# A change to a kernel

A Trainium2 kernel in raw Bass. Each change is traced through the code before it is run; then its result is given, and at the end why.

## The inputs

From the reference program:

~~~python
kernel_name = 'mk_seq_preln_d1_jaxref_r8_45c972'
~~~

The reference program's inputs, by name, type and shape:

~~~text
L0_attn_x: float32 [32, 256, 128]
L0_attn_Wq: float32 [4, 128, 128]
L0_attn_bq: float32 [4, 128]
L0_attn_Wk: float32 [4, 128, 128]
L0_attn_bk: float32 [4, 128]
L0_attn_Wv: float32 [4, 128, 128]
L0_attn_bv: float32 [4, 128]
L0_attn_Wo: float32 [4, 128, 128]
L0_attn_bo: float32 [4, 128]
L0_attn_u_bias: float32 [4, 16, 8]
L0_attn_W1: float32 [4, 512, 128]
L0_attn_b1: float32 [4, 512]
L0_attn_W2: float32 [4, 128, 512]
L0_attn_b2: float32 [4, 128]
L0_attn_ln1_w: float32 [4, 128]
L0_attn_ln1_b: float32 [4, 128]
L0_attn_ln2_w: float32 [4, 128]
L0_attn_ln2_b: float32 [4, 128]
L0_ffn_router_w: float32 [16, 128]
L0_ffn_correction_bias: float32 [16]
L0_ffn_gate_w: float32 [16, 128, 32]
L0_ffn_up_w: float32 [16, 128, 32]
L0_ffn_down_w: float32 [16, 32, 128]
L0_ffn_shared_gate_w: float32 [256, 128]
L0_ffn_shared_up_w: float32 [256, 128]
L0_ffn_shared_down_w: float32 [128, 256]
~~~

## The kernel

This version passes the check below. Parts that the changes do not touch are left out, as marked.

~~~python
from contextlib import ExitStack
from dataclasses import dataclass
import numpy as np
import concourse.bass as bass
from concourse import mybir
F32 = mybir.dt.float32
F32R = mybir.dt.float32r
BF16 = mybir.dt.bfloat16
ALU = mybir.AluOpType
ACT = mybir.ActivationFunctionType
AX_X = mybir.AxisListType.X
B, S, D = 32, 256, 128
# ... lines 13 to 45 left out
NT = B * T
GU = E * EH + HS
GT = 4
# ... lines 49 to 61 left out
def at_least(eng, sem, value):
    if not isinstance(value, int) or value > 0:
        eng.wait_ge(sem, value)
# ... lines 65 to 130 left out
def early_parts(nc, ctx):
# ... lines 132 to 135 left out
    return Early(
        w_in=sb("w_in", [128, 2 * GU]), w_router=sb("w_router", [128, E]),
        bias_rows=sb("bias_rows", [128, E]), eye=sb("eeye", [128, 128]), x0=sb("x0", [128, GT, D]),
        stats=sb("estats", [128, GT, 6]), mv=sb("emv", [128, GT, 2]), ve=sb("eve", [128, GT]),
        rstd=sb("erstd", [128, GT]), xn=sb("exn", [128, GT, D]),
# ... lines 141 to 143 left out
def layers_program(nc, a, h_all, ex):
    with ExitStack() as ctx:
# ... lines 146 to 149 left out
        bank = ctx.enter_context(nc.psum_tensor("bank", [128, 8, 512], F32))
        w_qkv = sb("w_qkv", [128, LAYERS, 3 * D])
        w_now = sb("w_now", [128, 2, 2, 2 * D], F32R)
        w_o = sb("w_o", [128, LAYERS, D])
        w_1 = sb("w_1", [128, DI])
        w_1_parts = sb("w_1_parts", [128, 2, DI], F32R)
        w_2 = sb("w_2", [128, LAYERS, FC, D])
        b_v = sb("b_v", [128, LAYERS, D])
        b_o = sb("b_o", [128, LAYERS, D])
        b_2 = sb("b_2", [128, LAYERS, D])
# ... lines 160 to 174 left out
        xn1 = sb("xn1", [128, T, D])
# ... lines 176 to 182 left out
        v_tok = sb("v_tok", [128, VR, T, D])
# ... lines 184 to 196 left out
        ctx_tok = sb("ctx_tok", [128, T * D])
# ... lines 198 to 202 left out
        xn2 = sb("xn2", [128, T, D])
# ... lines 204 to 290 left out
        def live(n):
            return 0 <= n < N
# ... lines 293 to 296 left out
        def _(sp):
# ... lines 298 to 300 left out
            def on_all(name):
                return a[name].rearrange("(o l) n -> o l n", o=1).broadcast_to([128, LAYERS, D])
# ... lines 303 to 325 left out
                    sp.dma_start(w_2[:, ly], a["w_2"].rearrange("l (c p) n -> p l c n", p=128)[:, ly]
                                 ).then_inc(later_landed if ly == 0 else w_rest_landed, 16)
                if s >= 1 and s % 3 == 1 and 3 + s // 3 < len(X_STARTS):
                    rows_of_x(3 + s // 3)
                if s in (12, 14, 17):
                    ly = 1 + (12, 14, 17).index(s)
                    sp.dma_start(w_qkv[:, ly], a["w_qkv"][ly]).then_inc(w_rest_landed, 16)
            def experts_early():
                sp.dma_start(ex.w_in[:], a["w_in"]).then_inc(ex.landed, 16)
                sp.dma_start(ex.w_router[:], a["router"]).then_inc(ex.landed, 16)
                sp.dma_start(ex.bias_rows[:], a["correction"].rearrange("(o e) -> o e", o=1).broadcast_to([128, E])
                             ).then_inc(ex.landed, 16)
                sp.dma_start(ex.eye[:], a["c_eye"]).then_inc(ex.landed, 16)
                sp.dma_start(ex.x0[:].rearrange("p (b t) d -> p b t d", b=GT // T), x_tiles[:, 0:GT // T]
                             ).then_inc(ex.landed, 16)
            def exchange(n):
                sp.wait_ge(cosines_used, n + 1)
                at_least(sp, rot_ready, n)
                for c in range(4):
                    o = 32 * (c ^ 1)
                    sp.dma_start(turn_x[32 * c:32 * c + 32], turn_c[o:o + 32]).then_inc(turn_landed, 16)
            def content(n):
                r = n % RING
                sp.wait_ge(stack_cleared, RING)
                sp.wait_ge(keys_placed, min(n + 1, RING))
                sp.wait_ge(qk_rest, n + 1)
                at_least(sp, scoresT_done[A_LAST], n - RING + 1)
                for c in range(NP):
                    sp.dma_start(qstack[c:128:LANE, r].bitcast(F32), base[:, PARTS_Q[c], 0].bitcast(F32)
                                 ).then_inc(stack_landed[r], 16)
                    sp.dma_start(kstack[c:128:LANE, r].bitcast(F32), base[:, PARTS_K[c], 1].bitcast(F32)
                                 ).then_inc(stack_landed[r], 16)
            def turned_content(n):
                r = n % RING
                sp.wait_ge(rot_rest, n + 1)
                for c in range(NP):
                    sp.dma_start(qstack[NP + c:128:LANE, r].bitcast(F32), base[:, PARTS_Q[c], 2].bitcast(F32)
                                 ).then_inc(rot_landed[r], 16)
            def maxima(n):
                r = n % RING
                sp.wait_ge(maxrows_ready, n + 1)
                for i in range(2):
                    sp.dma_start(qstack[MROW + i:128:ROWS, r].bitcast(F32), maxrows[i * H:(i + 1) * H, :].bitcast(F32)
                                 ).then_inc(maxrows_landed, 16)
            def experts_second():
                sp.wait_ge(cosines_used, N)
                sp.dma_start(turn[:].rearrange("p b (t d) -> p b t d", t=T), x_tiles[:, GT // T:2 * GT // T]
                             ).then_inc(ex.second_landed, 16)
            for s in SLOTS:
                if live(s - 1):
                    turned_content(s - 1)
                if live(s - 3):
                    maxima(s - 3)
                if live(s):
                    content(s)
                if live(s):
                    exchange(s)
                loads_behind(s)
                if s == N - B // 2:
                    experts_early()
                if s == N + 1:
                    experts_second()
                if s > 0 and s % B == B // 2 and layer(s) + 1 < LAYERS:
                    sp.wait_ge(w1_split, 2 * (layer(s) + 1))
                    sp.dma_start(w_1[:], a["w_1"][layer(s) + 1]).then_inc(w1_landed, 16)
        @block.tensor
        def _(pe):
            def f1(n):
                pe.wait_ge(xn1_ready, 2 * (n + 1))
                bank_left(pe, (live(n - 4), exp_done[0], n - 3))
                for t in range(T):
                    last = pe.transpose(bank[:, F1_BANK, t * 128:(t + 1) * 128], xn1[:, t], eye)
                last.then_inc(xn1_turned, 1)
            def f2(n):
                p = layer(n) % 2
                x = [xn1T_parts[:, p] for p in range(2)]
                def w(i):
                    return [w_now[:, p, part, i * D:(i + 1) * D] for part in range(2)]
                pe.wait_ge(xn1_low, n + 1)
                pe.wait_ge(weights_now, layer(n) + 1)
                bank_left(pe, (live(n - 2), max_done[1], n - 1), (live(n - 1), cosines_used, n))
                product_of_parts(pe, bank[:, QK_BANK, 0:S], w(0), x)
                product_of_parts(pe, bank[:, QK_BANK, S:2 * S], w(1), x).then_inc(qk_done, 1)
            def values(n):
                pe.wait_ge(xn1T_ready, n + 1)
                bank_left(pe, (live(n - 4), exp_done[2], n - 3))
                for t in range(T):
                    last = pe.matmul(bank[:, V_BANK, t * D:(t + 1) * D], xn1T[:, t * 128:(t + 1) * 128],
                                     w_qkv[:, layer(n), 2 * D:3 * D], start=True, stop=True)
                last.then_inc(v_done, 1)
            def m_mask(k, half):
                heads = 4 if k < 2 else 2
                for b in range(TILES):
                    rows = slice(b * ROWS, (b + 1) * ROWS)
                    v = bank[:, M_BANK[k] + b, :].rearrange("p (h k) -> p h k", h=heads)
                    c = (0 if k < 2 else 128) + half * 64
                    pe.matmul(v[:, :, c:c + 64], pick_half[rows, half], mask_half[rows, half, 0:heads],
                              start=(half == 0), stop=True, skip_group_check=True)
            def m_masks(n, k):
                if k == 0:
                    bank_left(pe, (live(n), max_done[4], n + 1))
                    bank_left(pe, (live(n - 3), h1_ready, n - 2), (live(n), max_done[4], n + 1))
                elif k == 1:
                    bank_left(pe, (live(n - 5), h2_ready, n - 4))
                    bank_left(pe, (live(n - 4), xn2T_ready, n - 3), (live(n + 1), cosines_used, n + 2))
                elif k == 2:
                    bank_left(pe, (live(n - 2), exp_done[0], n - 1))
                    bank_left(pe, (live(n + 2), xn1T_ready, n + 3), (live(n - 2), exp_done[0], n - 1))
                elif k == 3:
                    bank_left(pe, (live(n), max_done[2], n + 1))
                elif k == 4:
# ... lines 437 to 543 left out
            def b2(n):
                pe.wait_ge(ctx_ready, n + 1)
                bank_left(pe, (live(n + 1), exp_done[3], n + 2), (live(n - 1), h1_ready, n))
                for t in range(T):
                    last = pe.transpose(bank[:, CTX_BANK, t * 128:(t + 1) * 128], ctx_tok[:, t * D:(t + 1) * D], eye)
# ... lines 549 to 670 left out
        def _(act):
# ... lines 672 to 704 left out
            def load_table(count, function):
                at_least(act, tables_loaded, count)
                act.activation(table_probe[:], expo[:, 0:1], function).then_inc(tables_loaded, 1)
            def gelu(n):
                if n == 0:
                    act.wait_ge(later_landed, 16 * LATER_DMAS)
                for c in range(FC):
                    act.wait_ge(up_done[c // 2], n + 1)
                    if c == 0:
                        at_least(act, down_done, n)
                    act.activation(hidden[:, c], bank[:, UP_BANK[c // 2], (c % 2) * S:(c % 2 + 1) * S], ACT.Gelu,
                                   bias=b_1[:, layer(n), c:c + 1]).then_inc(gelu_done, 1)
            def place_keys(r):
                act.copy(kstack[:, r], keys_f.unsqueeze(1).broadcast_to([128, PLACES, S])).then_inc(keys_placed, 1)
            act.wait_ge(keys_landed, 16)
            place_keys(0)
            place_keys(1)
            act.wait_ge(first_landed, 32)
            act.wait_ge(expo_filled, 1)
            for s in SLOTS:
                if live(s):
                    xn1T_out(s)
                if live(s - 5):
                    ctxT_out(s - 5)
                if live(s - 6):
                    xn2T_out(s - 6)
                if live(s - 4):
                    exp_round(s - 4, 1)
                if live(s - 4):
                    exp_round(s - 4, 4)
                if live(s - 4):
                    exp_round(s - 4, 2)
                if s == 0:
                    act.wait_ge(consts_landed, 16 * CONST_DMAS)
                if live(s):
                    split_first(s)
                if s in (0, 1):
                    place_keys(2 + s)
                if s == 2:
                    act.wait_ge(keys_placed, RING)
                    act.wait_ge(consts_cast, 4)
                if live(s - 6):
                    load_table(2 * (s - 6), ACT.Gelu)
                    gelu(s - 6)
                    load_table(2 * (s - 6) + 1, ACT.Exp)
                if live(s - 4):
                    context_copy(s - 4)
                if live(s - 3):
                    exp_round(s - 3, 5)
                if live(s - 3):
                    exp_round(s - 3, 0)
                if live(s - 3):
                    exp_round(s - 3, 3)
        @block.vector
        def _(dve):
            dve.memset(expo[:], -0.5).then_inc(expo_filled, 1)
            for r in (2, 3):
                dve.memset(qstack[:, r].bitcast(F32), 0.0).then_inc(stack_cleared, 1)
            def cast_masks(i):
                tile = (mask_half, maskT_half)[i]
                dve.tensor_copy(tile[:], later_f[:, i].unsqueeze(2).broadcast_to([128, 2, 4, 64])
                                ).then_inc(consts_cast, 1)
            def normalize_in(n):
                for t in range(T):
                    tile = h_all[:, n, t]
                    last = dve.tensor_scalar(tile, tile, mv1[:, t, 0:1], rstd1[:, T + t:T + t + 1],
                                             ALU.subtract, ALU.mult)
                last.then_inc(ln0_done, 1)
            def norm_stats(stats, mv, stats_sem, mv_sem, n):
                for t in range(T):
                    last = dve.bn_stats(stats[:, t], h_all[:, n % B, t])
                last.then_inc(stats_sem, 1)
                dve.wait_ge(stats_sem, n + 1)
                for t in range(T):
                    last = dve.bn_aggr(mv[:, t], stats[:, t])
                last.then_inc(mv_sem, 1)
            def norm_apply(xn, mv, rstd, rstd_sem, used_sem, xn_sem, n):
                dve.wait_ge(rstd_sem, n + 1)
                at_least(dve, used_sem, n)
                for t in range(T):
                    dve.tensor_scalar(xn[:, t], h_all[:, n % B, t], mv[:, t, 0:1], rstd[:, t:t + 1],
                                      ALU.subtract, ALU.mult).then_inc(xn_sem, 1)
            def stats_1(n):
                if n < B:
                    dve.wait_ge(x_landed[sum(start <= n for start in X_STARTS) - 1], 16)
                at_least(dve, h2_ready, n - B + 1)
                norm_stats(stats1, mv1, stats1_done, mv1_ready, n)
            def apply_1(n):
                norm_apply(xn1, mv1, rstd1, rstd1_ready, xn1_turned, xn1_ready, n)
            def stats_2(n):
                dve.wait_ge(h1_ready, n + 1)
                norm_stats(stats2, mv2, stats2_done, mv2_ready, n)
            def apply_2(n):
                norm_apply(xn2, mv2, rstd2, rstd2_ready, xn2_turned, xn2_ready, n)
            def turn_cosines(n):
                dve.wait_ge(qk_first, n + 1)
                at_least(dve, turn_landed, 64 * n)
                dve.scalar_tensor_tensor(turn_c[:], bank[:, QK_BANK, 0:S], b_cols[:, layer(n), 2:3], turn[:, 1],
                                         ALU.add, ALU.mult).then_inc(cosines_used, 1)
            def turn_sines(n):
                dve.wait_ge(qk_first, n + 1)
                at_least(dve, rot_ready, n)
                dve.scalar_tensor_tensor(turn_s[:], bank[:, QK_BANK, 0:S], b_cols[:, layer(n), 2:3], turn[:, 0],
                                         ALU.add, ALU.mult).then_inc(sines_used, 1)
            def v_out(n):
                dve.wait_ge(v_done, n + 1)
                at_least(dve, vpad_ready, n - VR + 1)
                dve.tensor_tensor(v_tok[:, n % VR], bank[:, V_BANK, 0:S].rearrange("p (t c) -> p t c", t=T),
                                  b_v[:, layer(n)].unsqueeze(1).broadcast_to([128, T, D]), ALU.add
                                  ).then_inc(v_ready, 1)
            def split_rest(n):
                dve.wait_ge(qk_first, n + 1)
                for src in range(2):
                    last = dve.scalar_tensor_tensor(base[:, 1, src], bank[:, QK_BANK, src * S:(src + 1) * S],
                                                    b_cols[:, layer(n), src:src + 1],
                                                    base[:, 0, src].bitcast(F32), ALU.add, ALU.subtract)
# ... lines 821 to 843 left out
                dve.wait_ge(context_turned, n + 1)
                v = bank[:, TURN_BANK, :].rearrange("p (h w) -> p h w", w=HW)
                dve.reciprocal(rsum[:], v[:, :, HD]).then_inc(rsum_ready, 1)
                dve.wait_ge(rsum_ready, n + 1)
                at_least(dve, ctx_turned, n)
                dve.tensor_tensor(ctx_tok[:].rearrange("p (h w) -> p h w", w=HD), v[:, :, 0:HD],
                                  rsum[:].unsqueeze(2).broadcast_to([128, T * H, HD]), ALU.mult
                                  ).then_inc(ctx_ready, 1)
            def resid_1(n):
                h = h_all[:, n % B].rearrange("p t c -> p (t c)")
                dve.wait_ge(bo_added, n + 1)
                dve.wait_ge(proj_done, n + 1)
                dve.tensor_tensor(h, bank[:, PROJ_BANK, 0:S], h, ALU.add).then_inc(h1_ready, 1)
            def experts_stats():
                h = h_all[:, 0:2].rearrange("p b t d -> p (b t) d")
                dve.wait_ge(ex.landed, 16 * EX_DMAS)
                dve.wait_ge(h2_ready, N - B + 2)
                dve.tensor_tensor(h, ex.x0[:], h, ALU.add).then_inc(ex.x1_ready, 1)
                dve.wait_ge(ex.x1_ready, 1)
                for t in range(GT):
                    last = dve.bn_stats(ex.stats[:, t], h_all[:, t // 2, t % 2])
                last.then_inc(ex.stats_done, 1)
                dve.wait_ge(ex.stats_done, 1)
                for t in range(GT):
                    last = dve.bn_aggr(ex.mv[:, t], ex.stats[:, t])
                last.then_inc(ex.mv_ready, 1)
            def experts_stats_second():
                h = h_all[:, 2:4].rearrange("p b t d -> p (b t) d")
                dve.wait_ge(ex.second_landed, 16)
                dve.wait_ge(h2_ready, N - B + 4)
                dve.tensor_tensor(h, turn[:].rearrange("p b (t d) -> p (b t) d", t=T), h, ALU.add).then_inc(ex.x1_ready, 1)
                dve.wait_ge(ex.x1_ready, 2)
                for t in range(GT):
                    last = dve.bn_stats(ex.stats[:, t], h_all[:, 2 + t // 2, t % 2])
                last.then_inc(ex.stats_done, 1)
                dve.wait_ge(ex.stats_done, 2)
                dve.wait_ge(ex.xn_ready, 1)
                for t in range(GT):
                    last = dve.bn_aggr(ex.mv[:, t], ex.stats[:, t])
                last.then_inc(ex.mv_ready, 1)
            def experts_norm():
                dve.wait_ge(ex.rstd_ready, 1)
                for t in range(GT):
                    last = dve.tensor_scalar(ex.xn[:, t], h_all[:, t // 2, t % 2], ex.mv[:, t, 0:1],
                                             ex.rstd[:, t:t + 1], ALU.subtract, ALU.mult)
                last.then_inc(ex.xn_ready, 1)
            def resid_2(n):
                h = h_all[:, n % B].rearrange("p t c -> p (t c)")
                dve.wait_ge(b2_added, n + 1)
                dve.wait_ge(down_done, n + 1)
                dve.tensor_tensor(h, bank[:, DOWN_BANK, 0:S], h, ALU.add).then_inc(h2_ready, 1)
            for s in SLOTS:
                if live(s + 1):
                    stats_1(s + 1)
                if live(s - 2):
                    max_round(s - 2, 2)
                if live(s - 2):
                    max_round(s - 2, 1)
                if live(s - 2):
                    max_round(s - 2, 4)
                if live(s):
                    v_out(s)
                if live(s - 2):
                    max_round(s - 2, 3)
                if live(s):
                    turn_sines(s)
                if live(s - 5):
                    resid_1(s - 5)
                if live(s):
                    split_rest(s)
                if live(s):
                    turn_cosines(s)
                if live(s + 1):
                    apply_1(s + 1)
                if s == -1:
                    dve.wait_ge(halves_landed, 16)
                    dve.tensor_copy(pick_half[:], picks_f).then_inc(consts_cast, 1)
                    cast_masks(0)
                    cast_masks(1)
                    dve.wait_ge(consts_landed, 16 * CONST_DMAS)
                    dve.tensor_tensor(b_cols[:, :, 2:3], b_cols[:, :, 2:3], u_cols[:], ALU.add).then_inc(consts_cast, 1)
                    dve.wait_ge(consts_cast, 4)
                if live(s + 1) and s + 1 < B:
                    normalize_in(s + 1)
                if live(s - 5):
                    stats_2(s - 5)
                if live(s - 2):
                    max_round(s - 2, 0)
                if live(s - 1):
                    max_round(s - 1, 5)
                if live(s - 2):
                    max_parts(s - 2)
                if live(s - 5):
                    apply_2(s - 5)
                if live(s - 4):
                    divide(s - 4)
                if live(s - 2):
                    maxrows_out(s - 2)
                if live(s - 6):
                    resid_2(s - 6)
                if s == N + 3:
                    experts_stats()
                if s == N + 4:
                    experts_norm()
                    experts_stats_second()
        @block.gpsimd
        def _(pool):
            def power_in(n):
                pool.wait_ge(mv1_ready, n + 1)
                pool.tensor_scalar(ve1[:, T:2 * T], mv1[:, :, 1], EPS_IN, None, ALU.add)
                pool.tensor_scalar(ve1[:, 0:T], mv1[:, :, 1], 1 + EPS_LAYER, EPS_LAYER * EPS_IN, ALU.mult, ALU.add
# ... lines 955 to 958 left out
            def power(ve, mv, rstd, mv_sem, ve_sem, rstd_sem, n):
                pool.wait_ge(mv_sem, n + 1)
                pool.tensor_scalar(ve[:, 0:T], mv[:, :, 1], EPS_LAYER, None, ALU.add).then_inc(ve_sem, 1)
                pool.wait_ge(ve_sem, n + 1)
                pool.tensor_tensor(rstd[:, 0:T], ve[:, 0:T], expo[:, 0:T], ALU.pow).then_inc(rstd_sem, 1)
            def split_qkv(ly):
# ... lines 965 to 967 left out
                w, high = w_qkv[:, ly, 0:2 * D], w_now[:, ly % 2, 0]
# ... lines 969 to 994 left out
            def turned(n):
# ... lines 996 to 998 left out
                pool.tensor_tensor(rotated[:], turn_s[:], turn_x[:], ALU.add).then_inc(rot_ready, 1)
# ... lines 1000 to 1014 left out
            def add_row(n, rows, landed, dmas, read_sem, value, added_sem):
# ... lines 1016 to 1021 left out
                pool.tensor_tensor(h, h, rows[:, layer(n)].unsqueeze(1).broadcast_to([128, T, D]), ALU.add
                                   ).then_inc(added_sem, 1)
            def clear_stack(r):
                pool.memset(qstack[:, r].bitcast(F32), 0.0).then_inc(stack_cleared, 1)
# ... lines 1026 to 1031 left out
            clear_stack(0)
            clear_stack(1)
# ... lines 1034 to 1037 left out
            for s in SLOTS:
# ... lines 1039 to 1046 left out
                if s in (N + 4, N + 5):
                    g = s - N - 3
                    pool.wait_ge(ex.mv_ready, g)
                    pool.tensor_scalar(ex.ve[:], ex.mv[:, :, 1], 1e-5, None, ALU.add).then_inc(ex.ve_ready, 1)
# ... lines 1051 to 1071 left out
def experts_program(nc, a, h_all, out, ex):
    with ExitStack() as ctx:
# ... lines 1074 to 1077 left out
        bank = ctx.enter_context(nc.psum_tensor("ebank", [128, 8, 512], F32))
        NG = NT // GT
# ... lines 1080 to 1084 left out
        w_down = sb("w_down", [128, GU // 128, D])
        expo = sb("eexpo", [128, GT])
        xin = sb("xin", [128, 2, GT, D])
# ... lines 1088 to 1113 left out
        hT = sb("hT", [128, GU // 128, 128])
        ot = sb("ot", [128, 2, GT, D])
# ... lines 1116 to 1120 left out
        xT_ready = sem("exT_ready")
        weights_split = sem("weights_split")
        xT_high = sem("xT_high")
        xT_low = sem("xT_low")
        logits_done = sem("logits_done")
        score_ready = sem("score_ready")
        route = sem("route")
        route_end = sem("route_end")
        combine_ready = sem("combine_ready")
        in_done = sem("in_done")
        table_probe = sb("etable_probe", [128, 1])
        etables_loaded = sem("etables_loaded")
        gate_ready = sem("gate_ready")
        act_ready = sem("act_ready")
        hw_ready = sem("hw_ready")
        h_turned = sem("h_turned")
        hT_ready = sem("hT_ready")
        down_done = sem("edown_done")
        out_ready = sem("out_ready")
        out_landed = [sem(f"out_landed{i}") for i in range(2)]
        h_groups = h_all[:].rearrange("p b t d -> p (b t) d").rearrange("p (q t) d -> p q t d", t=GT)
        h_tiles = h_all[:].rearrange("p b t d -> p (b t) d")
        x_groups = a["x"].rearrange("b (t p) d -> (b t) p d", p=128).rearrange("(q t) p d -> q p t d", t=GT)
        out_groups = out.rearrange("b (t p) d -> (b t) p d", p=128).rearrange("(q t) p d -> q p t d", t=GT)
        ROUTE, GROUP_LINKS = 17, 10
        def live(n):
            return not isinstance(n, int) or 0 <= n < NG
        def live_tile(n):
            return not isinstance(n, int) or 0 <= n < NT
        def slots(eng, slot):
            for q in range(-2, NG + 1):
                slot(q, q % 2)
        block = ctx.enter_context(nc.Block())
        @block.sync
        def _(sp):
            sp.dma_start(w_down[:], a["w_down"].rearrange("(c p) n -> p c n", p=128)).then_inc(weights_landed, 16)
            def load(q, v):
                if live(q):
                    wait_alone(sp, x1_ready, q - 1, apart_sp)
                    sp.dma_start(xin[:, v % 2], x_groups[q]).then_inc(xin_landed[v % 2], 16)
            def slot(q, v):
                if not (isinstance(q, int) and q < -1):
                    load(q + 3, v + 3)
                if live(q - 1):
                    wait_alone(sp, out_ready, GT * q, apart_sp)
                    sp.dma_start(out_groups[q - 1], ot[:, (v - 1) % 2]).then_inc(out_landed[(v - 1) % 2], 16)
            slots(sp, slot)
            for r in range(2):
                sp.wait_ge(out_landed[r], 16 * (NG // 2))
        @block.tensor
        def _(pe):
            pe.wait_ge(ex.landed, 16 * EX_DMAS)
# ... lines 1173 to 1185 stand in the diff
                last.then_inc(logits_done, 1)
            def product(n, v, u, i):
                if i == 0:
                    at_least(pe, act_ready, n - 1)
                if n == 0 and i == 0:
                    pe.wait_ge(weights_split, 2)
                if u == 0 and i == 0:
                    pe.wait_ge(xT_low, n // GT + 1)
                last = product_of_parts(pe, bank[:, 3 * (u % 2) + i, :],
                                        [xT_parts[:, v % 2, p, u] for p in range(2)],
                                        [w_in_parts[:, p, i * 512:(i + 1) * 512] for p in range(2)])
                if i == 2:
                    last.then_inc(in_done, 1)
            def h_turn(n, u, half):
                if half == 0:
                    pe.wait_ge(hw_ready, n + 1)
                    at_least(pe, hT_ready, 2 * n)
                else:
                    pe.wait_ge(hT_ready, 2 * n + 1)
                for i in range(3):
                    c = 3 * half + i
                    src = hw[:, u % 2, c * 128:(c + 1) * 128] if c < E * EH // 128 else \
                        act_all[:, u % 2, c * 128:(c + 1) * 128]
                    last = pe.transpose(bank[:, 7, i * 128:(i + 1) * 128], src, eye[:])
                last.then_inc(h_turned, 1)
            def down(n):
                pe.wait_ge(hT_ready, 2 * (n + 1))
# ... lines 1213 to 1222 stand in the diff
                for u in range(GT):
                    n = GT * q + u
                    if live(q):
                        product(n, v, u, 0)
                    if u == 0 and live(q + 1):
                        x_turn(q + 1)
                    if u == 1 and live(q + 1):
                        router(q + 1, v + 1)
                    if live_tile(n - 2):
                        h_turn(n - 2, u, 0)
                    if live(q):
                        product(n, v, u, 1)
                    if live_tile(n - 2):
                        h_turn(n - 2, u, 1)
                    if live(q):
                        product(n, v, u, 2)
                    if live_tile(n - 2):
                        down(n - 2)
            slots(pe, slot)
        @block.scalar
        def _(act):
            def half_out(n, half):
                act.wait_ge(h_turned, 2 * n + half + 1)
                if half == 0:
                    at_least(act, down_done, n)
                act.copy(hT[:, 3 * half:3 * half + 3].rearrange("p c n -> p (c n)"), bank[:, 7, 0:384]
                         ).then_inc(hT_ready, 1)
            def load_table(count, function):
                at_least(act, etables_loaded, count)
                act.activation(table_probe[:], expo[:, 0:1], function).then_inc(etables_loaded, 1)
            act.wait_ge(filled, 1)
            def slot(q, v):
                for u in range(GT):
                    n = GT * q + u
                    if live_tile(n - 1):
                        act.wait_ge(in_done, n)
                        at_least(act, act_ready, n - 2)
                        b = 3 * ((u - 1) % 2)
                        act.activation(gate_act[:, (u - 1) % 2],
                                       bank[:, b:b + 3].rearrange("p b c -> p (b c)")[:, 0:GU], ACT.Silu
                                       ).then_inc(gate_ready, 1)
                    if u == 1 and live(q + 1):
                        load_table(2 * (q + 1), ACT.Sigmoid)
                    if live_tile(n - 2):
                        half_out(n - 2, 0)
                    if u == 1 and live(q + 1):
                        act.wait_ge(logits_done, q + 2)
# ... lines 1270 to 1276 stand in the diff
                        act.copy(xT[:, (v + 1) % 2].rearrange("p t c -> p (t c)"), bank[:, 6, :]
# ... lines 1278 to 1283 stand in the diff
            slots(act, slot)
        @block.vector
        def _(dve):
            dve.memset(expo[:], -0.5)
            dve.memset(gs[:, :, 0:6], HIGH)
            dve.memset(gs[:, :, 10:14], LOW)
            dve.memset(grep[:], HIGH)
            dve.memset(cand[:, :, E:E + 4], HIGH)
            dve.memset(crep[:], HIGH).then_inc(filled, 1)
            dve.wait_ge(filled, 1)
            dve.wait_ge(ex.landed, 16 * EX_DMAS)
            dve.tensor_copy(w_in_parts[:, 0], w_in[:]).then_inc(weights_split, 1)
            dve.wait_ge(weights_split, 1)
            dve.tensor_tensor(w_in_parts[:, 1], w_in[:], w_in_parts[:, 0].bitcast(F32), ALU.subtract
                              ).then_inc(weights_split, 1)
            def residual(q, v):
                dve.wait_ge(xin_landed[v % 2], 16 * (q // 2))
                h = h_groups[:, q]
                dve.tensor_tensor(h, xin[:, v % 2], h, ALU.add).then_inc(x1_ready, 1)
                wait_alone(dve, x1_ready, q + 1, apart_dve)
                for t in range(GT):
                    last = dve.bn_stats(stats[:, t], h_groups[:, q, t])
                last.then_inc(stats_done, 1)
                wait_alone(dve, stats_done, q + 1, apart_dve)
                for t in range(GT):
                    last = dve.bn_aggr(mv[:, t], stats[:, t])
                last.then_inc(mv_ready, 1)
            def norm(q):
                dve.wait_ge(rstd_ready, q + 1)
                at_least(dve, xn_turned, q)
                for t in range(GT):
                    last = dve.tensor_scalar(xn[:, t], h_groups[:, q, t], mv[:, t, 0:1], rstd[:, t:t + 1],
                                             ALU.subtract, ALU.mult)
                last.then_inc(xn_ready, 1)
            step = [0]
            def link(q, ins):
                step[0] += 1
                ins.then_inc(route, 1)
                wait_alone(dve, route, ROUTE * q + step[0], apart_dve)
            def routing_groups_1(q):
                step[0] = 0
                dve.wait_ge(score_ready, q + 1)
                link(q, dve.tensor_tensor(biased[:], score[:], bias_rows[:].unsqueeze(1).broadcast_to([128, GT, E]),
                                          ALU.add))
                v = biased[:].rearrange("p t (g a b) -> p (t g) a b", g=G, a=2)
                dve.tensor_tensor(larger[:], v[:, :, 0], v[:, :, 1], ALU.max)
                link(q, dve.tensor_tensor(smaller[:], v[:, :, 0], v[:, :, 1], ALU.min))
                dve.tensor_tensor(tops[:, 0], larger[:, :, 0], larger[:, :, 1], ALU.max)
                dve.tensor_tensor(tops[:, 1], larger[:, :, 0], larger[:, :, 1], ALU.min)
                link(q, dve.tensor_tensor(tops[:, 2], smaller[:, :, 0], smaller[:, :, 1], ALU.max))
                link(q, dve.tensor_tensor(tops[:, 1], tops[:, 1], tops[:, 2], ALU.max))
                link(q, dve.tensor_tensor(gs[:, :, 6:10], tops[:, 0].rearrange("p (t g) -> p t g", g=G),
                                          tops[:, 1].rearrange("p (t g) -> p t g", g=G), ALU.add))
                for t in range(GT):
                    last = dve.max(gtop[:, t], gs[:, t, 6:14])
                link(q, last)
                link(q, dve.tensor_copy(grep[:, :, 0:2], gtop[:, :, 0:2]))
            def routing_groups_2(q):
                for t in range(GT):
                    last = dve.match_replace(gout[:, t], grep[:, t], gs[:, t, 0:10], LOW)
                link(q, last)
                link(q, dve.tensor_tensor(kept[:], gout[:, :, 6:10], gs[:, :, 6:10], ALU.is_equal))
                link(q, dve.tensor_scalar(pen[:], kept[:], LOW, None, ALU.mult))
                assert step[0] == GROUP_LINKS, step[0]
            def routing_experts(q, v):
                step[0] = GROUP_LINKS
                link(q, dve.tensor_tensor(cand[:, :, 0:E].rearrange("p t (g k) -> p t g k", g=G),
                                          biased[:].rearrange("p t (g k) -> p t g k", g=G),
                                          pen[:].unsqueeze(3).broadcast_to([128, GT, G, E // G]), ALU.add))
                for t in range(GT):
                    last = dve.max(ctop[:, t], cand[:, t, 0:E])
                link(q, last)
                link(q, dve.tensor_copy(crep[:, :, 0:4], ctop[:, :, 0:4]))
                for t in range(GT):
                    last = dve.match_replace(cout[:, t], crep[:, t], cand[:, t], LOW / 2)
                link(q, last)
                link(q, dve.tensor_tensor(chosen[:], cout[:, :, 0:E], cand[:, :, 0:E], ALU.not_equal))
                link(q, dve.tensor_tensor(wsel[:], chosen[:], score[:], ALU.mult))
                link(q, dve.tensor_reduce(wsum[:], wsel[:], AX_X, ALU.add))
                assert step[0] == ROUTE, step[0]
                dve.tensor_scalar(wsum1[:], wsum[:], 1e-20, None, ALU.add).then_inc(route_end, 1)
                dve.wait_ge(route_end, 2 * q + 1)
                dve.reciprocal(winv[:], wsum1[:]).then_inc(route_end, 1)
                dve.wait_ge(route_end, 2 * q + 2)
                at_least(dve, hw_ready, GT * (q - 1))
                dve.tensor_tensor(combine[:, v % 2], wsel[:], winv[:].unsqueeze(2).broadcast_to([128, GT, E]),
                                  ALU.mult).then_inc(combine_ready, 1)
            def gating(n, u):
                g = bank[:, 3 * (u % 2):3 * (u % 2) + 3].rearrange("p b c -> p (b c)")
                at_least(dve, h_turned, 2 * (n - 1))
                at_least(dve, hw_ready, n - 1)
                dve.wait_ge(gate_ready, n + 1)
                dve.tensor_tensor(act_all[:, u % 2], g[:, GU:2 * GU], gate_act[:, u % 2], ALU.mult
                                  ).then_inc(act_ready, 1)
            def result(n, v, u):
# ... lines 1379 to 1385 stand in the diff
                    if live_tile(n - 3):
                        result(n - 3, v if u == 3 else v - 1, (u - 3) % GT)
                    if live_tile(n - 1):
                        gating(n - 1, u - 1)
                    if u == 0 and live(q):
                        routing_experts(q, v)
                    if u == 1 and live(q + 2) and q + 2 > 1:
                        residual(q + 2, v + 2)
                    if u == 2 and live(q + 1):
                        routing_groups_1(q + 1)
                    if u == 3 and live(q + 1):
                        routing_groups_2(q + 1)
                    if u == 3 and live(q + 2) and q + 2 > 1:
                        norm(q + 2)
            norm(1)
            slots(dve, slot)
        @block.gpsimd
        def _(pool):
            pool.wait_ge(filled, 1)
            def slot(q, v):
                for u in range(GT):
                    n = GT * q + u - 1
                    if u == 2 and live(q + 2) and q + 2 > 1:
                        wait_alone(pool, mv_ready, q + 3, apart_pool)
                        pool.tensor_scalar(ve[:], mv[:, :, 1], 1e-5, None, ALU.add).then_inc(ve_ready, 1)
                        pool.wait_ge(ve_ready, q + 3)
                        pool.tensor_tensor(rstd[:], ve[:], expo[:], ALU.pow).then_inc(rstd_ready, 1)
                    if u == 1 and live(q + 1):
                        pool.wait_ge(xT_high, q + 2)
                        at_least(pool, in_done, GT * q)
                        p = (v + 1) % 2
                        pool.tensor_tensor(xT_parts[:, p, 1], xT[:, p], xT_parts[:, p, 0].bitcast(F32),
                                           ALU.subtract).then_inc(xT_low, 1)
                    if live_tile(n):
                        c = combine[:, (v if u > 0 else v - 1) % 2, (u - 1) % GT]
                        if u == 1:
                            pool.wait_ge(combine_ready, q + 1)
                        pool.wait_ge(act_ready, n + 1)
                        at_least(pool, h_turned, 2 * (n - 1))
                        pool.tensor_tensor(hw[:, (u - 1) % 2].rearrange("p (e h) -> p e h", e=E),
                                           act_all[:, (u - 1) % 2, 0:E * EH].rearrange("p (e h) -> p e h", e=E),
                                           c.unsqueeze(2).broadcast_to([128, E, EH]), ALU.mult).then_inc(hw_ready, 1)
            slots(pool, slot)
def kernel(**inputs):
    import concourse.bacc as bacc
    from concourse.bass_utils import run_bass_kernel_spmd
    def i(name):
        return np.asarray(inputs[name])
    heads = np.empty((TILES, PLACES), np.int64)
    for hd in range(H):
        half, c, j = hd // 8, hd % 8 // 2, hd % 2
        heads[c % TILES, (2 * half + j) * 2 + c // TILES] = hd
    feature = (heads[:, None, :] * HD + np.arange(HD)[None, :, None]).reshape(D)
    wq, bq, u = i("L0_attn_Wq"), i("L0_attn_bq"), i("L0_attn_u_bias").reshape(LAYERS, D)
    arrays = {
        "x": i("L0_attn_x"),
        "w_qkv": np.concatenate([wq[:, feature], i("L0_attn_Wk")[:, feature], i("L0_attn_Wv")],
                                axis=1).transpose(0, 2, 1),
        "b_cols": np.stack([bq[:, feature], i("L0_attn_bk")[:, feature], bq[:, feature]], axis=1).reshape(LAYERS * 3, D).T,
# ... lines 1445 to 1452 left out
        "ln_cols": np.stack([i("L0_attn_ln1_w"), i("L0_attn_ln1_b"), i("L0_attn_ln2_w"), i("L0_attn_ln2_b")],
                            axis=1).reshape(LAYERS * 4, D).T,
        "router": i("L0_ffn_router_w").T,
        "correction": i("L0_ffn_correction_bias"),
        "w_in": np.concatenate([i("L0_ffn_gate_w").transpose(1, 0, 2).reshape(D, E * EH),
                                i("L0_ffn_shared_gate_w").T,
                                i("L0_ffn_up_w").transpose(1, 0, 2).reshape(D, E * EH),
                                i("L0_ffn_shared_up_w").T], axis=1),
        "w_down": np.concatenate([i("L0_ffn_down_w").reshape(E * EH, D), i("L0_ffn_shared_down_w").T], axis=0),
# ... lines 1462 to 1467 left out
    out = nc.dram_tensor("out", (B, S, D), F32, kind="ExternalOutput").ap()
    with nc.sbuf_tensor("h_all", [128, B, T, D], F32) as h_all:
# ... lines 1470 to 1475 left out
~~~

## The check

Each version is built for the chip and then run in the instruction-level simulator with its race detector on. The run must end, and the outputs must be finite and agree with the reference within bounds. A version can fail by a data race, a semaphore race, a deadlock, NaN or inf, wrong values, a read of memory that it has not written, or a refusal by the build. The simulator fills memory that was never written with NaN and refuses most reads of bytes that still belong to an earlier tile.

## Change 1, to the kernel above

~~~diff
--- before.py
+++ after.py
@@ -1173,13 +1173,11 @@
             def x_turn(q):
                 pe.wait_ge(xn_ready, q + 1)
                 at_least(pe, score_ready, q)
-                at_least(pe, out_ready, GT * (q - 1) - 2)
                 for t in range(GT):
                     last = pe.transpose(bank[:, 6, t * 128:(t + 1) * 128], xn[:, t], eye[:])
                 last.then_inc(xn_turned, 1)
             def router(q, v):
                 pe.wait_ge(xT_ready, q + 1)
-                at_least(pe, out_ready, GT * (q - 1) - 1)
                 for t in range(GT):
                     last = pe.matmul(bank[:, 6, t * E:(t + 1) * E], xT[:, v % 2, t], w_router[:],
                                      start=True, stop=True)
@@ -1213,10 +1211,8 @@
                 if n == 0:
                     pe.wait_ge(weights_landed, 16)
                 at_least(pe, out_ready, n)
-                pe.wait_ge(xT_ready, min((n + 2) // GT + 2, NG))
-                pe.wait_ge(score_ready, min((n + 1) // GT + 2, NG))
                 for c in range(GU // 128):
-                    last = pe.matmul(bank[:, 6, 0:D], hT[:, c], w_down[:, c], start=(c == 0),
+                    last = pe.matmul(bank[:, 7, 384:384 + D], hT[:, c], w_down[:, c], start=(c == 0),
                                      stop=(c == GU // 128 - 1))
                 last.then_inc(down_done, 1)
             def slot(q, v):
@@ -1270,7 +1266,6 @@
                         at_least(act, combine_ready, q + 1)
                         act.activation(score[:].rearrange("p t e -> p (t e)"), bank[:, 6, 0:GT * E], ACT.Sigmoid
                                        ).then_inc(score_ready, 1)
-                        load_table(2 * (q + 1) + 1, ACT.Silu)
                     if u == 0 and live(q + 1):
                         act.wait_ge(xn_turned, q + 2)
                         at_least(act, in_done, GT * q)
@@ -1278,6 +1273,8 @@
                                  ).then_inc(xT_ready, 1)
                     if live_tile(n - 2):
                         half_out(n - 2, 1)
+                    if u == 1 and live(q + 1):
+                        load_table(2 * (q + 1) + 1, ACT.Silu)
                     if u == 0 and live(q + 1):
                         act.wait_ge(xT_ready, q + 2)
                         act.copy(xT_parts[:, (v + 1) % 2, 0], xT[:, (v + 1) % 2]).then_inc(xT_high, 1)
@@ -1379,7 +1376,7 @@
                 dve.wait_ge(down_done, n + 1)
                 if u == 0 and not (isinstance(n, int) and n < 2 * GT):
                     dve.wait_ge(out_landed[v % 2], 16 * (n // (2 * GT)))
-                dve.tensor_tensor(ot[:, v % 2, u], bank[:, 6, 0:D], h_tiles[:, n], ALU.add).then_inc(out_ready, 1)
+                dve.tensor_tensor(ot[:, v % 2, u], bank[:, 7, 384:384 + D], h_tiles[:, n], ALU.add).then_inc(out_ready, 1)
             def slot(q, v):
                 for u in range(GT):
                     n = GT * q + u
~~~

### Trace

1. Hunks in order.
- `x_turn` loses `at_least(pe, out_ready, GT * (q - 1) - 2)`; it writes bank 6, all 512 columns.
- `router` loses `at_least(pe, out_ready, GT * (q - 1) - 1)`; it writes bank 6 columns 0:GT*E.
- `down` loses its waits on `xT_ready` and `score_ready`, and its output moves from `bank[:, 6, 0:D]` to `bank[:, 7, 384:384 + D]`.
- On ACT, `load_table(2 * (q + 1) + 1, ACT.Silu)` moves from just after the sigmoid to after `half_out(n - 2, 1)`.
- `result` on DVE reads bank 7 columns 384:512 instead of bank 6 columns 0:128.

2. Space in bank 7. D = 128, so columns 384:512 end exactly at the 512 fp32 of one bank. `h_turn` writes `i * 128` for i = 0..2, columns 0:384, and `half_out` reads `bank[:, 7, 0:384]`. The bytes are disjoint from those of `down`, and the operand is legal for a matmul and for a DVE read.

3. Bank 6 without the `out_ready` waits. Could `x_turn(q)` overwrite something unread? Its users are now `x_turn`, `router`, the ACT copy to `xT` and the ACT sigmoid. `x_turn(q)` keeps `at_least(pe, score_ready, q)`, so the sigmoid of group q-1 has finished. `router(q)` keeps `xT_ready, q + 1`, so the copy has read the transposes. With `down` and `result` gone from bank 6, the removed waits guarded nothing else there.

4. Accumulation in bank 7. The Trainium skill's PSUM page says a first matmul clears the written-bits of its whole bank in the quadrants written. Could a transpose into bank 7 break the sum of `down`? The six matmuls of `down(n)` are issued consecutively, with `start=(c == 0)` on the first, and nothing else goes between them on PE. Matmuls run in program order, so the group is whole. A later transpose may clear bits, but not data. The sum survives.

5. The moved table load. Take q = 0, u = 1: the Sigmoid load waits for 2 and makes `etables_loaded` 3; the sigmoid runs; `half_out(-1, 1)` is dead; the Silu load waits for 3 and makes 4. At q = 1 the Sigmoid load waits for 4. The order of increments is unchanged, and the delayed copy in `half_out` is not tied to Silu. The next Silu activation is at u = 2, still later. No cycle appears, since the load waits only on earlier ACT work.

6. Bank 7 between engines. Can DVE read it in `result(k)` while PE writes it in `h_turn(k+1, 0)`? Take k = 4. PE issues `down(4)` at the end of the slot with n = 6. In the slot with n = 7 it issues `product(7, ..., 0)`, waiting `act_ready, 6`, then `h_turn(5, u, 0)`, waiting `hw_ready >= 6` and `hT_ready >= 10`. DVE at n = 7 runs `result(4)`, then `gating(6)`.
- `act_ready` 6 comes from `gating(5)`, issued at DVE's n = 6, before `result(4)`.
- `hw_ready` 6 needs `act_ready` 6 and no later DVE step.
- `hT_ready` 10 is `half_out(4, 1)`, which `down(4)` itself awaited.
So no wait of `h_turn(5, u, 0)` reaches `out_ready` 5. The first PE wait that does is `at_least(pe, out_ready, n)` in `down(5)`, after both halves of `h_turn(5)`.

7. Is another line between them an order? In the u = 0 slots `x_turn(q + 1)` waits for `xn_ready, q + 2`, from `norm` run in an earlier group, and for `score_ready`; neither comes after this `result`. The half-1 transposes wait only for `hT_ready, 2 * n + 1`, which ACT gives. The pair stays unordered from tile 0 on: `result(0)` against `h_turn(1)`.

8. ACT joins the conflict: `half_out(5, 0)` waits `h_turned` 11 and `down_done` 5, never `out_ready`, so its read of bank 7 can meet the DVE read in `result(4)`. ACT against `down` is closed by `pe.wait_ge(hT_ready, 2 * (n + 1))`.

9. Do disjoint columns save it? The skill's PSUM page says that two engines in one bank and quadrant at once collide even at disjoint columns, two reads included. All 128 partitions are used, so every quadrant is shared. The old `down` and `result` kept bank 6, apart from the per-tile transposes in bank 7. Elsewhere `turn_cosines` waits `qk_first` before reading QK_BANK, which fits guarding by bank, though the increment is not printed.

10. Weighing. Bank 6, the table load and the accumulation hold. The unordered use of bank 7 by PE, ACT and DVE recurs on nearly every tile; the values would be right if only bytes counted. The forecast is a PSUM bank conflict, first possible between `result(0)` and `h_turn(1, u, 0)` or `half_out(1, 0)`. The remaining doubt is whether the detector counts columns that do not overlap.

Verdict before the run: it fails with a data race (chance of passing: 13 in 100).

### Result

The version failed with a data race.

~~~text
PsumBankConflict: PSUM bank conflict (core 0): DVE READ(ebank) and the earlier PE WRITE(ebank) both use PSUM bank 7, partitions 0-31, and nothing orders them: the earlier instruction is PE instruction #23869 and engine DVE is only synchronized with PE instructions through #23863.
Prior Instruction I-54898 :  PE Matmult out=[dt.float32@ebank_set+3840:[[4096, 128], [1, 128]]] in=[dt.float32@eeye_set:[[128, 128], [1, 128]], dt.float32@hw_set+768:[[1024, 128], [1, 128]]] start_tensor_calc=True stop_tensor_calc=True is_transpose=True tile_size=(128, 128) tile_position=(0, 0)  update:S[h_turned]++1
Current Instruction I-57552 : DVE TensorTensor wait:S[edown_done]>=1 out=[dt.float32@ot_set:[[1024, 128], [1, 128]]] in=[dt.float32@ebank_set+3968:[[4096, 128], [1, 128]], dt.float32@h_all_set:[[8192, 128], [1, 128]]] op=AluOpType.add  update:S[out_ready]++1
~~~

## Trying a fix

Steps 6 and 7 found it: DVE's `edown_done>=1` read at 3968 is `result(0)`; PE #23869, writing 3840 from `hw` 768, is `h_turn(1)` half 0, beyond #23863. Moving `down` caused it. `h_turn` needs `out_ready`; that also orders step 8's `half_out`.

~~~diff
--- before.py
+++ after.py
@@ -1199,4 +1199,5 @@
                     pe.wait_ge(hw_ready, n + 1)
                     at_least(pe, hT_ready, 2 * n)
+                    at_least(pe, out_ready, n)
                 else:
                     pe.wait_ge(hT_ready, 2 * n + 1)
~~~

`h_turn(n, u, 0)` now follows `result(n-1)`, and `half_out(n, 0)` follows it through `h_turned`. `result(n)` follows `half_out(n, 1)` through `hT_ready` and `down_done`. The risk is a cycle, but `result(n-1)` needs only `down(n-1)`, one PE slot earlier, and DVE work of earlier slots. `down(n)` already waited for the same count in the same slot. Bank 6 stays ordered by `score_ready` and `xT_ready`; only left-out lines leave doubt. Chance of passing: 91 in 100.

The patched version passed the check.

The run confirms the single added `at_least(pe, out_ready, n)`; the patched version was not run on a chip. The patch cures the fault and keeps the whole change. It gives up the overlap of `h_turn(n, u, 0)` with `result(n-1)`; the same wait in `down` now adds no order. The "needs only" before the run is false: for the first tile of a group, from the third group on, `result` also waits for `out_landed`.

## Why change 1 failed

The deciding rule is the one that step 9 takes from the skill's PSUM page, and the message confirms it: two engines in one bank and quadrant need an order. Before the change, `x_turn` and `router` waited for `out_ready`, and `down` for `xT_ready` and `score_ready`, to share bank 6.

A chip would be exposed too: by that page an actual overlap raises `PSUM_COLLISION` (1004), and a colliding read mostly returns wrong data.

The trace in hindsight. The forecast was right. Steps 6 and 7 decided it and hold, and step 10 named the printed pair.

The result settles step 10's doubt: the checker counts disjoint columns. Step 8's second conflict, `half_out` reading bank 7 beside `result`, follows from the code but was not reported. The patched version lacks it, because `half_out` waits for `h_turned`, and those transposes now wait for `out_ready`. Step 9's remark on `turn_cosines` rested on a left-out increment and was not needed. Step 5 is wrong to call the copy in `half_out` delayed: it is the Silu load that now comes after that copy. The outcome did not turn on this.

To carry over. When a matmul output moves into spare columns of another PSUM bank, list every engine's accesses to that bank and quadrant, and find the wait, or the chain of waits, that orders each pair of accesses by different engines. Disjoint columns do not replace that order.
